# A change to a kernel

A Trainium2 kernel in raw Bass. Each change is traced through the code before it is run; then its result is given, and at the end why.

## The kernel

This version passes the check below.

~~~python
import math
from contextlib import ExitStack
import numpy as np
import concourse.bass as bass
from concourse import mybir
F32, F32R, BF16, U32 = mybir.dt.float32, mybir.dt.float32r, mybir.dt.bfloat16, mybir.dt.uint32
ALU = mybir.AluOpType
ACT = mybir.ActivationFunctionType
AX = mybir.AxisListType
P = 128
EPS = 1e-5
NEG = -3.0e38
PARTS = 3
PART_STEP = (0, 2, 3)
STACKED = ((0, 0, 0, 1, 1, 2), (0, 1, 2, 0, 1, 0))
PRODUCTS = len(STACKED[0])
MAX_ROW = 96
K1, K2 = MAX_ROW, MAX_ROW + PARTS
HPG = 4
BANKFUL = ((4, 1), (3, 1), (2, 2), (1, 4))
UNIT = tuple((blocks, tuple(range(h, h + n))) for blocks, n in BANKFUL for h in range(0, HPG, n))
UNITS = len(UNIT)
ROW_END = tuple(max(u for u in range(UNITS) if UNIT[u][0] == blocks) for blocks in (4, 3, 2, 1))
PV_ORDER = tuple(sorted(range(len(ROW_END)), key=lambda row: ROW_END[row]))
LAG = 22
OUT_STEP = 3
PV_LAG = 6
SLOTS = 6
P_RING = 12
FC1_SLOTS = SLOTS - 1
POOL_CHUNK = 2
H_RING = 4
GATE_RING = 4
def build(nc, x, wqT, wkT, wvT, bq, bk, bv, wpT, bp, wg, alpha, lnwT, lnbT, w1, b1T, w2, b2T, out):
    B, T, C = x.shape
    E, F = w1.shape[0], w1.shape[2]
    D = 8
    H = C // D
    NT = T // P
    NG = H // HPG
    G = B * NG
    NK = F // P
    SCALE = float(D) ** -0.5
    extra = {}
    def at(g, u, *stage):
        extra.setdefault((g, u), []).append(stage)
    for b in range(1, B):
        g = NG * (b - 1)
        at(g, 0, "ln_stats", b)
        at(g, 1, "ln_agg", b)
        at(g, 3, "ln_apply", b)
        at(g + 1, 0, "xnT", b)
        at(g + 1, 3, "q", b)
        for i in range(4):
            at(g + 1, 5 + i, "split", b, 0, i)
        for part in range(PARTS):
            at(g + 1, 10, "stack", b, 0, part)
        at(g + 2, 0, "k", b)
        for i in range(4):
            at(g + 2, 2 + i, "split", b, 1, i)
        for part in range(PARTS):
            at(g + 2, 7, "stack", b, 1, part)
        at(g + 3, 0, "v", b)
    for g in range(G):
        at(g + 1, 0, "max_parts", g)
        at(g + 1, 6, "maxT", g)
        at(*divmod(g * UNITS + LAG + UNITS + PV_LAG, UNITS), "pv_out", g)
        if g < G - 1:
            at(g + OUT_STEP, 9, "oT", g)
        if g % NG == NG - 1:
            b = g // NG
            at(g + OUT_STEP - 1, 0, "residual", b)
            if b < B - 1:
                at(g + OUT_STEP + 1, 3, "onT", b)
                at(g + OUT_STEP + 2, 0, "proj", b)
    for i in range(E // 2):
        at(4 * (i + 1) - 2 * (i % 2), 3, "hidden_bias", i)
    for e in range(E):
        at(18 + e, 7, "scale_w1", e)
    at(0, 4, "init_ones")
    at(0, 5, "init_second")
    at(1, 3, "init_experts")
    ROUTE = (("r_stats1", 9, 7), ("r_agg1", 9, 9), ("r_xf", 10, 4), ("r_stats2", 10, 7), ("r_agg2", 10, 9),
             ("r_z", 11, 4), ("xfT", 14, 3), ("zT", 18, 3),
             ("gate", 20, 3), ("r_top", 20, 6), ("r_exp", 20, 8), ("r_comb", 21, 4), ("combT", 22, 3))
    for name, g, u in ROUTE:
        at(g, u, name, 0)
    MISC = ("xnT", "q", "k", "v", "maxT", "oT", "onT", "proj", "hidden_bias",
            "xfT", "zT", "gate", "combT", "outT")
    schedule, unread = [], []
    def read_misc():
        while unread:
            schedule.append(("read", unread.pop()))
    def add(*stages):
        for s in stages:
            if s[0] in MISC:
                read_misc()
                unread.append(s)
            schedule.append(s)
    add(("ln_stats", 0), ("ln_agg", 0), ("init_zeros",), ("ln_apply", 0), ("xnT", 0), ("q", 0))
    read_misc()
    add(("split", 0, 0, 0), ("stack", 0, 0, 0), ("k", 0), ("split", 0, 0, 1), ("split", 0, 0, 2),
        ("stack", 0, 0, 1))
    read_misc()
    add(("split", 0, 1, 0), ("stack", 0, 1, 0), ("split", 0, 0, 3), ("stack", 0, 0, 2), ("split", 0, 1, 1),
        ("split", 0, 1, 2), ("stack", 0, 1, 1), ("split", 0, 1, 3), ("stack", 0, 1, 2), ("init_v",), ("v", 0))
    for e in range(NG):
        at(G - NG + 2 + e, 3, "split_w1", e)
    END = G * UNITS + LAG
    for n in range(END + PV_LAG + 1):
        read_misc()
        if n == END:
            add(("split_w2", 0), ("fc1", 0))
        if n < G * UNITS:
            add(("pass1", n))
        if 0 <= n - LAG < G * UNITS:
            add(("pass2", n - LAG))
        pg, pu = divmod(n - LAG - PV_LAG, UNITS)
        if 0 <= pg < G and pu in ROW_END:
            add(("pv", pg, ROW_END.index(pu)))
        add(*extra.pop(divmod(n, UNITS), []))
    assert not extra
    AHEAD = {(0, 0): ("r_stats1", "r_agg1"), (1, 0): ("r_xf",), (1, 1): ("r_stats2", "r_agg2"),
             (2, 0): ("xfT",), (2, 1): ("r_z",), (3, 0): ("gate",), (3, 1): ("r_top",), (4, 0): ("zT",),
             (4, 1): ("r_exp",), (5, 0): ("r_comb",), (6, 0): ("combT",)}
    LAST = {(1, 0): ("oT", G - 1), (6, 0): ("onT", B - 1), (8, 0): ("proj", B - 1)}
    for i in range(1, B * E + 2):
        if i < B * E:
            add(("fc1", i))
        if i < E:
            add(("split_w2", i))
            if i + 3 in range(NG, E):
                add(("split_w1", i + 3))
        b, e = divmod(i - 1, E)
        for place in range(2):
            read_misc()
            if (i, place) in LAST:
                add(LAST[i, place])
            if b + 1 < B:
                add(*((r, b + 1) for r in AHEAD.get((e, place), ())))
            if place == 0:
                if i == 1:
                    add(("gates", 0))
                if i < B * E:
                    add(("gates", i))
                if i <= B * E:
                    add(("fc2", i - 1))
        if e == 0 and b > 0:
            add(("outT", b - 1))
    read_misc()
    misc_no = {}
    for s in schedule:
        if s[0] in MISC:
            misc_no[s] = len(misc_no)
    fills = [s for s in schedule if s[0] in ("pass1", "pass2")]
    slot_no = {s: i for i, s in enumerate(fills)}
    first_bank = len(fills) % SLOTS
    split_no = {}
    for s in schedule:
        if s[0] == "split":
            split_no[s] = len(split_no)
    with ExitStack() as ctx:
        def sb(name, shape, dt=F32, life=ctx):
            return life.enter_context(nc.sbuf_tensor(name, shape, dt))
        def sem(name):
            return ctx.enter_context(nc.semaphore(name))
        slots = ctx.enter_context(nc.psum_tensor("slots", [P, SLOTS, 512], F32))
        acc_bank = ctx.enter_context(nc.psum_tensor("acc_bank", [P, 512], F32))
        misc = ctx.enter_context(nc.psum_tensor("misc", [P, 512], F32))
        ident = sb("ident", [P, P])
        ident_b = sb("ident_b", [P, P], BF16)
        causal = sb("causal", [P, HPG, P], BF16)
        minus_half = sb("minus_half", [P, NT])
        euler = sb("euler", [P, NT])
        expert_idi = sb("expert_idi", [P, NT, E], mybir.dt.int32)
        expert_ids = sb("expert_ids", [P, NT, E])
        wqkv_s = sb("wqkv_s", [P, 3, P])
        bqk_s = sb("bqk_s", [P, 2])
        bv_s = sb("bv_s", [P, P])
        wp_s = sb("wp_s", [P, P])
        bp_s = sb("bp_s", [P, P])
        wg_s = sb("wg_s", [P, E])
        alpha_s = sb("alpha_s", [P, E])
        lnw_s = sb("lnw_s", [P, E])
        lnb_s = sb("lnb_s", [P, E])
        b1_s = sb("b1_s", [P, E * NK])
        b2_s = sb("b2_s", [P, E])
        w1_s = sb("w1_s", [P, E, F])
        w2_s = sb("w2_s", [P, E, NK * C])
        xt = sb("xt", [P, B * NT, C])
        stats = sb("stats", [P, NT, 6])
        mean_var = sb("mean_var", [P, NT, 2])
        var_eps = sb("var_eps", [P, NT])
        rstd = sb("rstd", [P, NT])
        xf = sb("xf", [P, NT, C])
        z = sb("z", [P, NT, C])
        xfT = sb("xfT", [P, T])
        zT_hi = sb("zT_hi", [P, 2, T], F32R)
        zT_lo = sb("zT_lo", [P, 2, T], F32R)
        gate_in = sb("gate_in", [P, NT, E])
        top = sb("top", [P, NT, E])
        top_at = sb("top_at", [P, NT, E], U32)
        top_atf = sb("top_atf", [P, NT, 2])
        diff = sb("diff", [P, NT])
        second = sb("second", [P, NT])
        denom = sb("denom", [P, NT])
        gates = sb("gates", [P, NT, 2])
        pick = sb("pick", [P, 2, NT, E])
        comb = sb("comb", [P, 2, NT, E])
        combT = sb("combT", [E, T])
        sumT = sb("sumT", [P, 2, T])
        comb_dram = nc.dram_tensor("comb_dram", [B, E, T], F32, kind="Internal").ap()
        with ExitStack() as attention:
            def sb_a(name, shape, dt=F32):
                return sb(name, shape, dt, attention)
            stack = [list(s) for s in zip(*([sb_a(f"stack_{'qk'[i]}{j}", [P, H, T], BF16) for i in range(2)]
                                            for j in range(2)))]
            v1 = sb_a("v1", [P, 2, NT, H, 32])
            probs = sb_a("probs", [P, P_RING, 512])
            xn = sb_a("xn", [P, NT, C])
            xnT = sb_a("xnT", [P, T])
            qk32 = sb_a("qk32", [P, 2, T])
            parts = sb_a("parts", [P, 2, PARTS, T], BF16)
            row_max = sb_a("row_max", [P, 2, HPG, NT])
            max_parts = sb_a("max_parts", [P, PARTS, NT * HPG], BF16)
            max_rows = sb_a("max_rows", [PARTS * NT * HPG, 2, P], BF16)
            oT = sb_a("oT", [P, 2, T])
            inv_sum = sb_a("inv_sum", [P, NT, HPG])
            on = sb_a("on", [P, NT, C])
            onT = sb_a("onT", [P, T])
        w_parts = [[sb(f"w{i + 1}_{'hi' if not j else 'lo'}", [P, E, F], F32R) for j in range(2)] for i in range(2)]
        hidden = sb("hidden", [P, H_RING, T])
        hidden_hi = sb("hidden_hi", [P, 2, NK, T], F32R)
        hidden_lo = sb("hidden_lo", [P, 2, NK, T], F32R)
        gate_rows = sb("gate_rows", [P, GATE_RING, T])
        scaled = sb("scaled", [P, 2, T])
        s_x = [sem(f"s_x{b}") for b in range(B)]
        s_wqkv, s_wp, s_w1, s_w2, s_small = (sem(n) for n in ("s_wqkv", "s_wp", "s_w1", "s_w2", "s_small"))
        s_pool = sem("s_pool")
        s_ident = sem("s_ident")
        s_vinit = sem("s_vinit")
        s_zero = [sem(f"s_zero{j}") for j in range(2)]
        s_minus = [sem(f"s_minus{j}") for j in range(2)]
        s_ids = sem("s_ids")
        s_ln = sem("s_ln")
        s_stats = sem("s_stats")
        s_var = sem("s_var")
        s_rstd = sem("s_rstd")
        s_xn, s_xf, s_z = sem("s_xn"), sem("s_xf"), sem("s_z")
        s_fill = sem("s_fill")
        s_free = sem("s_free")
        s_split = sem("s_split")
        s_stack = [[sem(f"s_stack_{'qk'[i]}{j}") for j in range(2)] for i in range(2)]
        s_pass1, s_max = sem("s_pass1"), sem("s_max")
        s_pass2, s_exp = sem("s_pass2"), sem("s_exp")
        s_cut, s_pv = sem("s_cut"), sem("s_pv")
        s_mpart = sem("s_mpart")
        s_mrow = [sem(f"s_mrow{j}") for j in range(2)]
        s_pvout = sem("s_pvout")
        s_inv = sem("s_inv")
        s_resid = sem("s_resid")
        s_w1s = sem("s_w1s")
        s_diff, s_second, s_comb = sem("s_diff"), sem("s_second"), sem("s_comb")
        s_w1hi, s_w1lo = sem("s_w1hi"), sem("s_w1lo")
        s_w2hi, s_w2lo = sem("s_w2hi"), sem("s_w2lo")
        s_zhi = sem("s_zhi")
        s_combst = sem("s_combst")
        s_gate = [sem(f"s_gate{j}") for j in range(GATE_RING)]
        s_h, s_gelu = sem("s_h"), sem("s_gelu")
        s_hhi = sem("s_hhi")
        s_hlo, s_hlo_pool = sem("s_hlo"), sem("s_hlo_pool")
        s_y, s_scaled, s_sum = sem("s_y"), sem("s_scaled"), sem("s_sum")
        s_done = sem("s_done")
        s_out = sem("s_out")
        def wait(eng, semaphore, value):
            if value > 0:
                eng.wait_ge(semaphore, value)
        def unit_of(n):
            g, u = divmod(n, UNITS)
            blocks, heads = UNIT[u]
            return g, u, blocks * P, heads
        def columns(n, slot):
            _, _, w, heads = unit_of(n)
            return slots[:, slot, 0:len(heads) * w].rearrange("p (h w) -> p h w", w=w)
        def probs_of(n):
            _, _, w, heads = unit_of(n)
            return probs[:, n % P_RING, 0:len(heads) * w].rearrange("p (h w) -> p h w", w=w)
        def wait_slot(eng, stage):
            i = slot_no[stage]
            if i >= SLOTS:
                kind, n = fills[i - SLOTS]
                wait(eng, s_max if kind == "pass1" else s_exp, n + 1)
            return i % SLOTS
        def wait_filled(eng, stage):
            wait(eng, s_fill, misc_no[stage] + 1)
        def wait_low(eng, j):
            if j >= 0:
                i, k = divmod(j, NK)
                if k == POOL_CHUNK:
                    eng.wait_ge(s_hlo_pool, i + 1)
                else:
                    eng.wait_ge(s_hlo, (NK - 1) * i + k + (k < POOL_CHUNK))
        def adds(i):
            return i - i // E
        def fc1_bank(j):
            return slots[:, (first_bank + j % FC1_SLOTS) % SLOTS, :]
        def fc2_bank(i):
            return acc_bank[:, :] if i % 2 == 0 else slots[:, (first_bank + FC1_SLOTS) % SLOTS, :]
        block = ctx.enter_context(nc.Block())
        def walk(handlers, fills_misc=False):
            for s in schedule:
                if s[0] == "read" and not fills_misc:
                    s = s[1]
                elif s[0] in MISC and not fills_misc:
                    continue
                if s[0] in handlers:
                    handlers[s[0]](*s[1:])
        @block.sync
        def _(sp):
            def load_x(b):
                sp.dma_start(xt[:, NT * b:NT * b + NT, :],
                             x[b].rearrange("(n p) c -> p n c", p=P)).then_inc(s_x[b], 16)
            load_x(0)
            for i, w in enumerate((wqT, wkT, wvT)):
                sp.dma_start(wqkv_s[:, i, :], w).then_inc(s_wqkv, 16)
            for i, v in enumerate((bq, bk)):
                sp.dma_start(bqk_s[:, i:i + 1], v.rearrange("(p a) -> p a", a=1)).then_inc(s_wqkv, 16)
            sp.dma_start(bv_s[:, :], bv.rearrange("(a c) -> a c", a=1).broadcast_to([P, C])).then_inc(s_wqkv, 16)
            load_x(1)
            sp.dma_start(wp_s[:, :], wpT).then_inc(s_wp, 16)
            sp.dma_start(bp_s[:, :], bp.rearrange("(a c) -> a c", a=1).broadcast_to([P, C])).then_inc(s_wp, 16)
            sp.dma_start(w1_s[:, :, :], w1.rearrange("e h f -> h e f")).then_inc(s_w1, 16)
            sp.dma_start(lnw_s[:, :], lnwT).then_inc(s_small, 16)
            sp.dma_start(lnb_s[:, :], lnbT).then_inc(s_small, 16)
            sp.dma_start(b1_s[:, :], b1T).then_inc(s_small, 16)
            sp.dma_start(wg_s[:, :], wg).then_inc(s_small, 16)
            sp.dma_start(b2_s[:, :], b2T).then_inc(s_small, 16)
            sp.dma_start(alpha_s[:, :], alpha.rearrange("(a c) -> a c", a=1).broadcast_to([P, E])).then_inc(s_small, 16)
            def stack_up(b, i, part):
                wait(sp, s_split, split_no[("split", b, i, PART_STEP[part])] + 1)
                wait(sp, s_zero[b % 2], 16 * 2 if b % 2 else i + 1)
                wait(sp, s_pass2, (b - 1) * NG * UNITS)
                for product in range(PRODUCTS):
                    if STACKED[i][product] == part:
                        r = product * D
                        sp.dma_start(stack[i][b % 2][r:r + D, :, :], parts[:, i, part, :])\
                          .then_inc(s_stack[i][b % 2], 16)
                if (b, i, part) == (0, 1, PARTS - 1):
                    sp.dma_start(w2_s[:, :, :].rearrange("p e (k c) -> p (e k) c", c=C),
                                 w2.rearrange("e (k p) h -> p (e k) h", p=P)).then_inc(s_w2, 16)
                    for later in range(2, B):
                        load_x(later)
            def init_second():
                sp.wait_ge(s_zero[0], 2)
                for i in range(2):
                    sp.dma_start(stack[i][1][PRODUCTS * D:MAX_ROW, :, :], stack[i][0][PRODUCTS * D:MAX_ROW, :, :])\
                      .then_inc(s_zero[1], 16)
                sp.wait_ge(s_minus[0], 1)
                sp.dma_start(stack[1][1][MAX_ROW:K2, :, :], stack[1][0][MAX_ROW:K2, :, :]).then_inc(s_minus[1], 16)
            def store_max(g):
                b, hg = divmod(g, NG)
                wait(sp, s_free, misc_no[("maxT", g)] + 1)
                sp.dma_start(stack[0][b % 2][MAX_ROW:K2, HPG * hg:HPG * hg + HPG, :], max_rows[:, g % 2, :])\
                  .then_inc(s_mrow[g % 2], 16)
            def store_comb(b):
                wait(sp, s_free, misc_no[("combT", b)] + 1)
                sp.dma_start(comb_dram[b], combT[:, :]).then_inc(s_combst, 16)
            def load_gates(i):
                b, e = divmod(i, E)
                if i == 0:
                    wait(sp, s_pv, G * NT)
                if e == 0:
                    wait(sp, s_combst, 16 * (b + 1))
                wait(sp, s_scaled, i + 1 - GATE_RING)
                sp.dma_start(gate_rows[:, i % GATE_RING, :], comb_dram[b, e:e + 1, :].broadcast_to([P, T]))\
                  .then_inc(s_gate[i % GATE_RING], 16)
            def store(b):
                wait(sp, s_done, b + 1)
                sp.dma_start(out[b].rearrange("(n p) c -> p n c", p=P),
                             xt[:, NT * b:NT * b + NT, :]).then_inc(s_out, 16)
            walk({"stack": stack_up, "init_second": init_second, "maxT": store_max, "combT": store_comb, "gates": load_gates, "outT": store})
            sp.wait_ge(s_out, 16 * B)
        @block.tensor
        def _(pe):
            def claim(stage):
                wait(pe, s_free, misc_no[stage])
            def transpose_tiles(stage, src):
                for n in range(NT):
                    mm = pe.transpose(misc[:, n * P:n * P + P], src[:, n, :], ident[:, :])
                mm.then_inc(s_fill, 1)
            def turn_xn(b):
                claim(("xnT", b))
                if b == 0:
                    pe.wait_ge(s_ident, 1)
                wait(pe, s_xn, b + 1)
                transpose_tiles(("xnT", b), xn)
            def project(b, i, name):
                claim((name, b))
                pe.wait_ge(s_wqkv, 16 * 6)
                pe.matmul(misc[:, :], wqkv_s[:, i, :], xnT[:, :], start=True, stop=True).then_inc(s_fill, 1)
            def project_v(b):
                claim(("v", b))
                for n in range(NT):
                    mm = pe.matmul(misc[:, n * P:n * P + P], xnT[:, n * P:n * P + P], wqkv_s[:, 2, :],
                                   start=True, stop=True)
                mm.then_inc(s_fill, 1)
            def pass1(n):
                g, u, w, heads = unit_of(n)
                b, hg = divmod(g, NG)
                slot = wait_slot(pe, ("pass1", n))
                if n % (NG * UNITS) == 0:
                    for i in range(2):
                        pe.wait_ge(s_stack[i][b % 2], 16 * PRODUCTS * (b // 2 + 1))
                cols = columns(n, slot)
                blk = w // P - 1
                q, k = stack[0][b % 2], stack[1][b % 2]
                pe.matmul(cols[:, :, w - P:w], ident_b[:, :], causal[:, 0:len(heads), :],
                          start=True, stop=False, skip_group_check=True)
                for i, h in enumerate(heads):
                    hh = HPG * hg + h
                    mm = pe.matmul(cols[:, i, :], q[0:K1, hh, blk * P:blk * P + P], k[0:K1, hh, 0:w],
                                   start=False, stop=True, skip_group_check=True)
                mm.then_inc(s_pass1, 1)
            def pass2(n):
                g, u, w, heads = unit_of(n)
                b, hg = divmod(g, NG)
                slot = wait_slot(pe, ("pass2", n))
                if n % (NG * UNITS) == 0 and b < 2:
                    pe.wait_ge(s_minus[b], 16 if b else 1)
                if u == 0:
                    pe.wait_ge(s_mrow[g % 2], 16 * (g // 2 + 1))
                cols = columns(n, slot)
                blk = NT - w // P
                q, k = stack[0][b % 2], stack[1][b % 2]
                for i, h in enumerate(heads):
                    hh = HPG * hg + h
                    mm = pe.matmul(cols[:, i, :], k[0:K2, hh, blk * P:blk * P + P], q[0:K2, hh, blk * P:T],
                                   start=True, stop=True)
                mm.then_inc(s_pass2, 1)
            def pv(g, row):
                b, hg = divmod(g, NG)
                last = g * UNITS + ROW_END[row]
                wait(pe, s_cut, last + 1)
                if row == 0:
                    wait(pe, s_pvout, g)
                    wait(pe, s_free, misc_no[("v", b)] + 1)
                for h in range(HPG):
                    u = next(u for u in range(UNITS) if UNIT[u][0] == NT - row and h in UNIT[u][1])
                    p = probs_of(g * UNITS + u)[:, h - UNIT[u][1][0], :]
                    mm = pe.matmul(acc_bank[32 * h:32 * h + 32, row * P:T], v1[:, b % 2, row, HPG * hg + h, :],
                                   p, start=(row == 0), stop=(row == PV_ORDER[-1]), tile_position=(0, 32 * h))
                mm.then_inc(s_pv, 1)
            def turn_max(g):
                claim(("maxT", g))
                wait(pe, s_mpart, 4 * (g + 1))
                pe.transpose(misc[:, :].bitcast(BF16)[0:PARTS * NT * HPG, 0:P],
                             max_parts[:, :, :].rearrange("p a m -> p (a m)"), ident_b[:, :]).then_inc(s_fill, 1)
            def turn_o(g):
                claim(("oT", g))
                wait(pe, s_pvout, g + 1)
                for n in range(NT):
                    mm = pe.transpose(misc[:, n * P:n * P + P], oT[:, g % 2, n * P:n * P + P], ident[:, :])
                mm.then_inc(s_fill, 1)
            def turn_on(b):
                claim(("onT", b))
                transpose_tiles(("onT", b), on)
            def project_out(b):
                claim(("proj", b))
                pe.wait_ge(s_wp, 32)
                for n in range(NT):
                    mm = pe.matmul(misc[:, n * P:n * P + P], onT[:, n * P:n * P + P], wp_s[:, :],
                                   start=True, stop=True)
                mm.then_inc(s_fill, 1)
            def hidden_bias(pair):
                claim(("hidden_bias", pair))
                pe.wait_ge(s_w1, 16)
                pe.wait_ge(s_small, 16 * 6)
                for e in range(2 * pair, 2 * pair + 2):
                    for k in range(NK):
                        i = e * NK + k
                        mm = pe.matmul(misc[:, i:i + 1], w1_s[:, e, k * P:k * P + P], lnb_s[:, e:e + 1],
                                       start=True, stop=True)
                mm.then_inc(s_fill, 1)
            def turn_xf(b):
                claim(("xfT", b))
                wait(pe, s_xf, b + 1)
                transpose_tiles(("xfT", b), xf)
            def turn_z(b):
                claim(("zT", b))
                wait(pe, s_z, b + 1)
                transpose_tiles(("zT", b), z)
            def gate(b):
                claim(("gate", b))
                for n in range(NT):
                    mm = pe.matmul(misc[:, n * E:n * E + E], xfT[:, n * P:n * P + P], wg_s[:, :],
                                   start=True, stop=True)
                mm.then_inc(s_fill, 1)
            def turn_comb(b):
                claim(("combT", b))
                wait(pe, s_comb, b + 1)
                for n in range(NT):
                    mm = pe.transpose(misc[0:E, n * P:n * P + P], comb[:, b % 2, n, :], ident[:, :])
                mm.then_inc(s_fill, 1)
            def three_passes(dst, w_hi, w_lo, m_hi, m_lo, first, last):
                pe.matmul(dst, w_hi, m_hi, start=first, stop=False)
                pe.matmul(dst, w_hi, m_lo, start=False, stop=False)
                return pe.matmul(dst, w_lo, m_hi, start=False, stop=last)
            def fc1(i):
                b, e = divmod(i, E)
                if b == 0:
                    wait(pe, s_w1lo, e + 1)
                if e == 0:
                    wait(pe, s_free, misc_no[("zT", b)] + 1)
                w_hi, w_lo = w_parts[0]
                for k in range(NK):
                    j = i * NK + k
                    if j < FC1_SLOTS:
                        wait(pe, s_exp, G * UNITS - SLOTS + j + 1)
                    wait(pe, s_gelu, j + 1 - FC1_SLOTS)
                    three_passes(fc1_bank(j), w_hi[:, e, k * P:k * P + P], w_lo[:, e, k * P:k * P + P],
                                 zT_hi[:, b % 2, :], zT_lo[:, b % 2, :], True, True).then_inc(s_h, 1)
            def fc2(i):
                e = i % E
                if i == 0:
                    wait(pe, s_pvout, G)
                if i < E:
                    wait(pe, s_w2lo, i + 1)
                wait(pe, s_scaled, i - 1)
                w_hi, w_lo = w_parts[1]
                for k in range(NK):
                    wait_low(pe, NK * i + k)
                    mm = three_passes(fc2_bank(i), w_hi[:, e, k * C:k * C + C], w_lo[:, e, k * C:k * C + C],
                                      hidden_hi[:, i % 2, k, :], hidden_lo[:, i % 2, k, :], k == 0, k == NK - 1)
                mm.then_inc(s_y, 1)
            def turn_out(b):
                claim(("outT", b))
                wait(pe, s_sum, adds(E * b + E - 1))
                for n in range(NT):
                    mm = pe.transpose(misc[:, n * P:n * P + P], sumT[:, b % 2, n * P:n * P + P], ident[:, :])
                mm.then_inc(s_fill, 1)
            walk({"xnT": turn_xn, "q": lambda b: project(b, 0, "q"), "k": lambda b: project(b, 1, "k"),
                  "v": project_v, "pass1": pass1, "pass2": pass2, "pv": pv, "maxT": turn_max, "oT": turn_o,
                  "onT": turn_on, "proj": project_out, "hidden_bias": hidden_bias, "xfT": turn_xf,
                  "zT": turn_z, "gate": gate, "combT": turn_comb, "fc1": fc1, "fc2": fc2,
                  "outT": turn_out}, fills_misc=True)
        @block.scalar
        def _(act):
            def copy_misc(stage, dst):
                wait_filled(act, stage)
                act.activation(dst, misc[:, :], ACT.Copy).then_inc(s_free, 1)
            def turn_xn(b):
                copy_misc(("xnT", b), xnT[:, :])
            def biased(b, i, name):
                wait_filled(act, (name, b))
                if b > 0:
                    wait(act, s_split, split_no[("split", b - 1, i, 3)] + 1)
                act.activation(qk32[:, i, :], misc[:, :], ACT.Identity, bias=bqk_s[:, i:i + 1]).then_inc(s_free, 1)
            def split(b, i, step):
                if step == 0 and b > 0:
                    act.wait_ge(s_stack[i][(b - 1) % 2], 16 * PRODUCTS * ((b - 1) // 2 + 1))
                if step == 0:
                    wait(act, s_free, misc_no[(("q", b), ("k", b))[i]] + 1)
                if step % 2 == 0:
                    wait(act, s_split, split_no[("split", b, i, step)])
                    act.activation(parts[:, i, step // 2, :], qk32[:, i, :], ACT.Copy).then_inc(s_split, 1)
            def pass2(n):
                slot = slot_no[("pass2", n)] % SLOTS
                wait(act, s_pass2, n + 1)
                if n >= P_RING:
                    old_g, old_u = divmod(n - P_RING, UNITS)
                    row = NT - UNIT[old_u][0]
                    wait(act, s_pv, NT * old_g + PV_ORDER.index(row) + 1)
                act.activation(probs_of(n), columns(n, slot), ACT.Exp, scale=SCALE).then_inc(s_exp, 1)
            def pv_out(g):
                wait(act, s_pv, NT * (g + 1))
                if g >= 2:
                    wait(act, s_fill, misc_no[("oT", g - 2)] + 1)
                act.activation(oT[:, g % 2, :], acc_bank[:, :], ACT.Copy).then_inc(s_pvout, 1)
            def split_w1(e):
                if e == 0:
                    wait(act, s_pass2, (G - NG) * UNITS)
                wait(act, s_w1s, e + 1)
                act.activation(w_parts[0][0][:, e, :], w1_s[:, e, :], ACT.Copy).then_inc(s_w1hi, 1)
            def split_w2(e):
                if e == 0:
                    wait(act, s_pass2, G * UNITS)
                    act.wait_ge(s_w2, 16)
                act.activation(w_parts[1][0][:, e, :], w2_s[:, e, :], ACT.Copy).then_inc(s_w2hi, 1)
            def turn_z(b):
                wait_filled(act, ("zT", b))
                if b >= 2:
                    wait(act, s_h, NK * E * (b - 1))
                act.activation(zT_hi[:, b % 2, :], misc[:, :], ACT.Copy).then_inc(s_zhi, 1)
            def fc1(i):
                b, e = divmod(i, E)
                if i == 0:
                    wait(act, s_pv, G * NT)
                wait(act, s_y, i - 1)
                for k in range(NK):
                    j = i * NK + k
                    wait(act, s_h, j + 1)
                    wait_low(act, j - H_RING)
                    if k % 2 == 0:
                        act.activation(hidden_hi[:, i % 2, k, :], fc1_bank(j), ACT.Gelu_apprx_tanh,
                                       bias=b1_s[:, e * NK + k:e * NK + k + 1])
                    act.activation(hidden[:, j % H_RING, :], fc1_bank(j), ACT.Gelu_apprx_tanh,
                                   bias=b1_s[:, e * NK + k:e * NK + k + 1]).then_inc(s_gelu, 1)
            def turn_comb(b):
                wait_filled(act, ("combT", b))
                wait(act, s_combst, 16 * b)
                act.activation(combT[:, :], misc[0:E, :], ACT.Copy).then_inc(s_free, 1)
            walk({"xnT": turn_xn, "q": lambda b: biased(b, 0, "q"), "k": lambda b: biased(b, 1, "k"),
                  "split": split, "pass2": pass2, "pv_out": pv_out, "onT": lambda b: copy_misc(("onT", b), onT[:, :]),
                  "xfT": lambda b: copy_misc(("xfT", b), xfT[:, :]),
                  "zT": turn_z, "split_w1": split_w1, "split_w2": split_w2,
                  "combT": turn_comb, "fc1": fc1})
        @block.vector
        def _(dve):
            chain = [0]
            def link(ins):
                ins.then_inc(s_ln, 1)
                chain[0] += 1
                dve.wait_ge(s_ln, chain[0])
            stats_no, variance_no = [0], [0]
            def variance(src):
                for n in range(NT):
                    last = dve.bn_stats(stats[:, n, :], src[:, n, :])
                last.then_inc(s_stats, 1)
                stats_no[0] += 1
            def aggregate(*_):
                dve.wait_ge(s_stats, stats_no[0])
                for n in range(NT):
                    last = dve.bn_aggr(mean_var[:, n, :], stats[:, n, :])
                link(last)
                dve.tensor_scalar(var_eps[:, :], mean_var[:, :, 1], EPS, None, ALU.add).then_inc(s_var, 1)
                variance_no[0] += 1
            def normalise(dst, src):
                wait(dve, s_rstd, variance_no[0])
                for n in range(NT):
                    last = dve.tensor_scalar(dst[:, n, :], src[:, n, :], mean_var[:, n, 0:1], rstd[:, n:n + 1],
                                             ALU.subtract, ALU.mult)
                return last
            def ln_stats(b):
                dve.wait_ge(s_x[b], 16)
                variance(xt[:, NT * b:NT * b + NT, :])
            def ln_apply(b):
                if b > 0:
                    wait_filled(dve, ("xnT", b - 1))
                normalise(xn, xt[:, NT * b:NT * b + NT, :]).then_inc(s_xn, 1)
            def split(b, i, step):
                if step % 2 == 1 and b == 0:
                    wait(dve, s_split, split_no[("split", b, i, step)])
                    dst = qk32[:, i, :] if step == 1 else parts[:, i, 2, :]
                    dve.tensor_tensor(dst, qk32[:, i, :], parts[:, i, step // 2, :], ALU.subtract)\
                       .then_inc(s_split, 1)
            def put_v(b):
                wait_filled(dve, ("v", b))
                if b == 0:
                    dve.wait_ge(s_vinit, 1)
                wait(dve, s_pv, (b - 1) * NG * NT)
                dve.tensor_tensor(v1[:, b % 2, :, :, 0:D],
                                  misc[:, :].rearrange("p (n h d) -> p n h d", h=H, d=D),
                                  bv_s[:, :].rearrange("p (a h d) -> p a h d", a=1, h=H)
                                  .broadcast_to([P, NT, H, D]), ALU.add).then_inc(s_free, 1)
            def pass1(n):
                g, u, w, heads = unit_of(n)
                slot = slot_no[("pass1", n)] % SLOTS
                wait(dve, s_pass1, n + 1)
                if u == 0 and g >= 2:
                    wait(dve, s_mpart, 4 * (g - 1))
                dve.tensor_reduce(row_max[:, g % 2, heads[0]:heads[-1] + 1, w // P - 1], columns(n, slot), AX.X, ALU.max)\
                   .then_inc(s_max, 1)
            def turn_max(g):
                wait_filled(dve, ("maxT", g))
                if g >= 2:
                    dve.wait_ge(s_mrow[g % 2], 16 * (g // 2))
                dve.tensor_copy(max_rows[:, g % 2, :], misc[:, :].bitcast(BF16)[0:PARTS * NT * HPG, 0:P])\
                   .then_inc(s_free, 1)
            def turn_o(g):
                b, hg = divmod(g, NG)
                wait_filled(dve, ("oT", g))
                o = misc[:, :].rearrange("p (n h d) -> p n h d", h=HPG, d=32)
                dve.reciprocal(inv_sum[:, :, :], o[:, :, :, D]).then_inc(s_inv, 1)
                dve.wait_ge(s_inv, g + 1)
                if hg == 0 and b > 0:
                    wait_filled(dve, ("onT", b - 1))
                dst = on[:, :, HPG * D * hg:HPG * D * (hg + 1)].rearrange("p n (h d) -> p n h d", d=D)
                scale = inv_sum[:, :, :].rearrange("p n (h a) -> p n h a", a=1).broadcast_to([P, NT, HPG, D])
                dve.tensor_tensor(dst, o[:, :, :, 0:D], scale, ALU.mult).then_inc(s_free, 1)
            def project_out(b):
                wait_filled(dve, ("proj", b))
                wait(dve, s_resid, b + 1)
                tile = xt[:, NT * b:NT * b + NT, :]
                dve.tensor_tensor(tile, misc[:, :].rearrange("p (n c) -> p n c", c=C), tile, ALU.add)\
                   .then_inc(s_free, 1)
            def hidden_bias(pair):
                wait_filled(dve, ("hidden_bias", pair))
                cols = slice(2 * NK * pair, 2 * NK * (pair + 1))
                dve.tensor_tensor(b1_s[:, cols], misc[:, cols], b1_s[:, cols], ALU.add).then_inc(s_free, 1)
            def scale_w1(e):
                wait(dve, s_free, misc_no[("hidden_bias", e // 2)] + 1)
                dve.tensor_scalar(w1_s[:, e, :], w1_s[:, e, :], lnw_s[:, e:e + 1], None, ALU.mult)\
                   .then_inc(s_w1s, 1)
            def stats1(b):
                wait(dve, s_free, misc_no[("proj", b)] + 1)
                variance(xt[:, NT * b:NT * b + NT, :])
            def make_xf(b):
                if b > 0:
                    wait_filled(dve, ("xfT", b - 1))
                normalise(xf, xt[:, NT * b:NT * b + NT, :]).then_inc(s_xf, 1)
            def stats2(b):
                dve.wait_ge(s_xf, b + 1)
                variance(xf)
            def make_z(b):
                if b > 0:
                    wait_filled(dve, ("zT", b - 1))
                normalise(z, xf).then_inc(s_z, 1)
            def gate(b):
                wait_filled(dve, ("gate", b))
                dve.tensor_copy(gate_in[:, :, :], misc[:, 0:NT * E].rearrange("p (n e) -> p n e", e=E))\
                   .then_inc(s_free, 1)
            def top_two(b):
                wait(dve, s_free, misc_no[("gate", b)] + 1)
                for n in range(NT):
                    last = dve.max(top[:, n, :], gate_in[:, n, :])
                link(last)
                for n in range(NT):
                    last = dve.max_index(top_at[:, n, :], top[:, n, :], gate_in[:, n, :])
                link(last)
                if b == 0:
                    dve.wait_ge(s_ids, 1)
                wait(dve, s_second, b)
                dve.tensor_tensor(diff[:, :], top[:, :, 1], top[:, :, 0], ALU.subtract).then_inc(s_diff, 1)
                link(dve.tensor_copy(top_atf[:, :, :], top_at[:, :, 0:2]))
                for j in range(2):
                    last = dve.tensor_tensor(pick[:, j, :, :], expert_ids[:, :, :],
                                             top_atf[:, :, j:j + 1].broadcast_to([P, NT, E]), ALU.is_equal)
                link(last)
            def combine(b):
                wait(dve, s_second, b + 1)
                link(dve.tensor_scalar(denom[:, :], second[:, :], 1.0, None, ALU.add))
                link(dve.reciprocal(gates[:, :, 0], denom[:, :]))
                link(dve.tensor_tensor(gates[:, :, 1], gates[:, :, 0], second[:, :], ALU.mult))
                for j in range(2):
                    last = dve.tensor_tensor(pick[:, j, :, :], pick[:, j, :, :],
                                             gates[:, :, j:j + 1].broadcast_to([P, NT, E]), ALU.mult)
                link(last)
                link(dve.tensor_tensor(pick[:, 0, :, :], pick[:, 0, :, :], pick[:, 1, :, :], ALU.add))
                dve.tensor_tensor(comb[:, b % 2, :, :], pick[:, 0, :, :],
                                  alpha_s[:, :].rearrange("p (a e) -> p a e", a=1).broadcast_to([P, NT, E]),
                                  ALU.mult).then_inc(s_comb, 1)
            def turn_z(b):
                wait(dve, s_zhi, b + 1)
                dve.tensor_tensor(zT_lo[:, b % 2, :], misc[:, :], zT_hi[:, b % 2, :].bitcast(F32), ALU.subtract)\
                   .then_inc(s_free, 1)
            def fc1(i):
                wait(dve, s_y, i - 1)
                for k in range(NK):
                    if k == POOL_CHUNK:
                        continue
                    j = i * NK + k
                    wait(dve, s_gelu, j + 1)
                    if k % 2 == 1:
                        dve.tensor_copy(hidden_hi[:, i % 2, k, :], hidden[:, j % H_RING, :]).then_inc(s_hhi, 1)
                        dve.wait_ge(s_hhi, (j + 1) // 2)
                    dve.tensor_tensor(hidden_lo[:, i % 2, k, :], hidden[:, j % H_RING, :],
                                      hidden_hi[:, i % 2, k, :].bitcast(F32), ALU.subtract).then_inc(s_hlo, 1)
            def fc2(i):
                b, e = divmod(i, E)
                wait(dve, s_y, i + 1)
                dve.wait_ge(s_gate[i % GATE_RING], 16 * (i // GATE_RING + 1))
                if e == 0:
                    dst = sumT[:, b % 2, :]
                    if b >= 2:
                        wait_filled(dve, ("outT", b - 2))
                else:
                    dst = scaled[:, i % 2, :]
                    wait(dve, s_sum, adds(i - 2))
                dve.scalar_tensor_tensor(dst, fc2_bank(i), b2_s[:, e:e + 1], gate_rows[:, i % GATE_RING, :],
                                         ALU.add, ALU.mult).then_inc(s_scaled, 1)
            def turn_out(b):
                wait_filled(dve, ("outT", b))
                tile = xt[:, NT * b:NT * b + NT, :]
                dve.tensor_tensor(tile, misc[:, :].rearrange("p (n c) -> p n c", c=C), tile, ALU.add)\
                   .then_inc(s_done, 1)
                dve.sem_inc(s_free, 1)
            walk({"ln_stats": ln_stats, "ln_apply": ln_apply, "split": split, "v": put_v, "pass1": pass1, "maxT": turn_max,
                  "oT": turn_o, "proj": project_out, "hidden_bias": hidden_bias, "scale_w1": scale_w1, "r_stats1": stats1,
                  "ln_agg": aggregate, "r_agg1": aggregate, "r_agg2": aggregate, "r_stats2": stats2, "r_xf": make_xf, "r_z": make_z, "gate": gate, "r_top": top_two, "r_comb": combine,
                  "zT": turn_z, "fc1": fc1, "fc2": fc2, "outT": turn_out})
        @block.gpsimd
        def _(pool):
            steps = [0]
            def link(ins):
                ins.then_inc(s_pool, 1)
                steps[0] += 1
                pool.wait_ge(s_pool, steps[0])
            link(pool.memset(minus_half[:, :], -0.5))
            link(pool.memset(euler[:, :], math.e))
            link(pool.memset(ident[:, :], 0.0))
            link(pool.affine_select(out=ident[:, :], in_=ident[:, :], compare_op=ALU.not_equal, fill=1.0,
                                    base=0, pattern=[[-1, P]], channel_multiplier=1))
            link(pool.tensor_copy(ident_b[:, :], ident[:, :]))
            link(pool.memset(causal[:, :, :], 0.0))
            pool.affine_select(out=causal[:, :, :], in_=causal[:, :, :], compare_op=ALU.is_ge, fill=NEG,
                               base=0, pattern=[[0, HPG], [-1, P]], channel_multiplier=1).then_inc(s_ident, 1)
            variance_no = [0]
            def rsqrt(*_):
                variance_no[0] += 1
                wait(pool, s_var, variance_no[0])
                pool.tensor_tensor(rstd[:, :], var_eps[:, :], minus_half[:, :], ALU.pow).then_inc(s_rstd, 1)
            def second_gate(b):
                wait(pool, s_diff, b + 1)
                pool.tensor_tensor(second[:, :], euler[:, :], diff[:, :], ALU.pow).then_inc(s_second, 1)
            def init_v(*_):
                link(pool.memset(v1[:, :, :, :, :].rearrange("p i n h d -> p (i n h) d"), 0.0))
                pool.memset(v1[:, :, :, :, D:D + 1].rearrange("p i n h d -> p (i n h) d"), 1.0).then_inc(s_vinit, 1)
                pool.wait_ge(s_vinit, 1)
            def init_zeros():
                pool.wait_ge(s_rstd, 1)
                for i in range(2):
                    pool.memset(stack[i][0][0:MAX_ROW, :, :].bitcast(F32), 0.0).then_inc(s_zero[0], 1)
                    pool.wait_ge(s_zero[0], i + 1)
            def init_ones():
                minus_ones = float(np.array([0xBF80BF80], np.uint32).view(np.float32)[0])
                pool.wait_ge(s_rstd, 2)
                pool.memset(stack[1][0][MAX_ROW:K2, :, :].bitcast(F32), minus_ones).then_inc(s_minus[0], 1)
                pool.wait_ge(s_minus[0], 1)
            def init_experts():
                link(pool.iota(expert_idi[:, :, :], pattern=[[0, NT], [1, E]], base=0, channel_multiplier=0))
                pool.tensor_copy(expert_ids[:, :, :], expert_idi[:, :, :]).then_inc(s_ids, 1)
            def split(b, i, step):
                if step % 2 == 1 and b > 0:
                    wait(pool, s_split, split_no[("split", b, i, step)])
                    dst = qk32[:, i, :] if step == 1 else parts[:, i, 2, :]
                    pool.tensor_tensor(dst, qk32[:, i, :], parts[:, i, step // 2, :], ALU.subtract)\
                        .then_inc(s_split, 1)
            def pass2(n):
                g, u, w, heads = unit_of(n)
                wait(pool, s_exp, n + 1)
                diag = probs_of(n)[:, :, 0:P]
                pool.affine_select(out=diag, in_=diag, compare_op=ALU.is_ge, fill=0.0, base=0,
                                   pattern=[[0, len(heads)], [1, P]], channel_multiplier=-1).then_inc(s_cut, 1)
            def split_max(g):
                wait(pool, s_max, UNITS * (g + 1))
                if g > 0:
                    wait_filled(pool, ("maxT", g - 1))
                source = row_max[:, g % 2, :, :].rearrange("p h n -> p (h n)")
                for step in range(4):
                    part = max_parts[:, (step + 1) // 2, :]
                    if step % 2 == 0:
                        ins = pool.tensor_copy(part, source)
                    else:
                        dst = source if step == 1 else part
                        ins = pool.tensor_tensor(dst, source, max_parts[:, step // 2, :], ALU.subtract)
                    ins.then_inc(s_mpart, 1)
                    pool.wait_ge(s_mpart, 4 * g + step + 1)
            def residual(b):
                wait(pool, s_xn, b + 1)
                pool.wait_ge(s_wp, 32)
                tile = xt[:, NT * b:NT * b + NT, :]
                pool.tensor_tensor(tile, tile, bp_s[:, :].rearrange("p (a c) -> p a c", a=1)
                                   .broadcast_to([P, NT, C]), ALU.add).then_inc(s_resid, 1)
            def low_w(e, i, source, high, low):
                wait(pool, high, e + 1)
                pool.tensor_tensor(w_parts[i][1][:, e, :], source[:, e, :], w_parts[i][0][:, e, :].bitcast(F32),
                                   ALU.subtract).then_inc(low, 1)
            def split_w1(e):
                low_w(e, 0, w1_s, s_w1hi, s_w1lo)
            def split_w2(e):
                low_w(e, 1, w2_s, s_w2hi, s_w2lo)
            def fc1(i):
                wait(pool, s_y, i - 1)
                j = i * NK + POOL_CHUNK
                wait(pool, s_gelu, j + 1)
                pool.tensor_tensor(hidden_lo[:, i % 2, POOL_CHUNK, :], hidden[:, j % H_RING, :],
                                   hidden_hi[:, i % 2, POOL_CHUNK, :].bitcast(F32), ALU.subtract)\
                    .then_inc(s_hlo_pool, 1)
            def fc2(i):
                b, e = divmod(i, E)
                if e > 0:
                    wait(pool, s_scaled, i + 1)
                    wait(pool, s_sum, adds(i - 1))
                    pool.tensor_tensor(sumT[:, b % 2, :], sumT[:, b % 2, :], scaled[:, i % 2, :], ALU.add)\
                        .then_inc(s_sum, 1)
            walk({"split_w1": split_w1, "split_w2": split_w2, "fc1": fc1, "fc2": fc2, "ln_agg": rsqrt, "r_agg1": rsqrt, "r_agg2": rsqrt, "init_v": init_v, "r_exp": second_gate,
                  "init_zeros": init_zeros, "init_ones": init_ones, "init_experts": init_experts, "split": split, "pass2": pass2, "max_parts": split_max,
                  "residual": residual})
NAMES = ("x", "wqT", "wkT", "wvT", "bq", "bk", "bv", "wpT", "bp", "wg", "alpha", "lnwT", "lnbT",
         "w1", "b1T", "w2", "b2T")
def kernel(L0_attn_x, L0_attn_W_qkv, L0_attn_b_qkv, L0_attn_W_proj, L0_attn_b_proj, L0_ffn_Wg, L0_ffn_alpha,
           L0_ffn_ln_w, L0_ffn_ln_b, L0_ffn_fc1_w, L0_ffn_fc1_b, L0_ffn_fc2_w, L0_ffn_fc2_b):
    import numpy as _np
    import concourse.bacc as _bacc
    from concourse import mybir as _mybir
    from concourse.bass_utils import run_bass_kernel_spmd as _run
    w_qkv, b_qkv = _np.asarray(L0_attn_W_qkv), _np.asarray(L0_attn_b_qkv)
    C = w_qkv.shape[1]
    E, F = _np.shape(L0_ffn_fc1_b)
    b1 = _np.asarray(L0_ffn_fc1_b).reshape(E, F // C, C).transpose(2, 0, 1).reshape(C, E * (F // C))
    wq, wk = (w_qkv[i * C:i * C + C].reshape(16, C // 16, C).transpose(1, 0, 2).reshape(C, C) for i in range(2))
    bq, bk = (b_qkv[i * C:i * C + C].reshape(16, C // 16).T.reshape(C) for i in range(2))
    values = (
        L0_attn_x, wq.T, wk.T, w_qkv[2 * C:3 * C].T, bq, bk, b_qkv[2 * C:3 * C],
        _np.asarray(L0_attn_W_proj).T, L0_attn_b_proj, L0_ffn_Wg, L0_ffn_alpha,
        _np.asarray(L0_ffn_ln_w).T, _np.asarray(L0_ffn_ln_b).T, L0_ffn_fc1_w, b1, L0_ffn_fc2_w, _np.asarray(L0_ffn_fc2_b).T,
    )
    nc = _bacc.Bacc("TRN2", target_bir_lowering=False, num_devices=1)
    arrays, args = {}, []
    for name, value in zip(NAMES, values):
        a = _np.ascontiguousarray(value)
        arrays[f"in_{name}"] = a
        args.append(nc.dram_tensor(f"in_{name}", a.shape, _mybir.dt.from_np(a.dtype), kind="ExternalInput").ap())
    out = nc.dram_tensor("out", arrays["in_x"].shape, _mybir.dt.float32, kind="ExternalOutput").ap()
    build(nc, *args, out)
    r = _run(nc, [arrays], core_ids=[0])
    return r.results[0]["out"]
~~~

## The check

Each version is built for the chip and then run in the instruction-level simulator with its race detector on. The run must end, and the outputs must be finite and agree with the reference within bounds. A version can fail by a data race, a semaphore race, a deadlock, NaN or inf, wrong values, a read of memory that it has not written, or a refusal by the build. The simulator fills memory that was never written with NaN and refuses most reads of bytes that still belong to an earlier tile.

## Change 1, to the kernel above

~~~diff
--- before.py
+++ after.py
@@ -46,20 +46,20 @@
         extra.setdefault((g, u), []).append(stage)
     for b in range(1, B):
         g = NG * (b - 1)
-        at(g, 0, "ln_stats", b)
-        at(g, 1, "ln_agg", b)
-        at(g, 3, "ln_apply", b)
-        at(g + 1, 0, "xnT", b)
-        at(g + 1, 3, "q", b)
+        at(g, 9, "ln_stats", b)
+        at(g, 10, "ln_agg", b)
+        at(g + 1, 0, "ln_apply", b)
+        at(g + 1, 3, "xnT", b)
+        at(g + 2, 0, "q", b)
         for i in range(4):
-            at(g + 1, 5 + i, "split", b, 0, i)
+            at(g + 2, 2 + i, "split", b, 0, i)
         for part in range(PARTS):
-            at(g + 1, 10, "stack", b, 0, part)
-        at(g + 2, 0, "k", b)
+            at(g + 2, 6, "stack", b, 0, part)
+        at(g + 2, 3, "k", b)
         for i in range(4):
-            at(g + 2, 2 + i, "split", b, 1, i)
+            at(g + 2, 6 + i, "split", b, 1, i)
         for part in range(PARTS):
-            at(g + 2, 7, "stack", b, 1, part)
+            at(g + 2, 10, "stack", b, 1, part)
         at(g + 3, 0, "v", b)
     for g in range(G):
         at(g + 1, 0, "max_parts", g)
@@ -74,15 +74,15 @@
                 at(g + OUT_STEP + 1, 3, "onT", b)
                 at(g + OUT_STEP + 2, 0, "proj", b)
     for i in range(E // 2):
-        at(4 * (i + 1) - 2 * (i % 2), 3, "hidden_bias", i)
+        at(4 * (i // 2 + 1) + i % 2, 3 * (1 - i % 2), "hidden_bias", i)
     for e in range(E):
-        at(18 + e, 7, "scale_w1", e)
+        at(18 + e, 10, "scale_w1", e)
     at(0, 4, "init_ones")
     at(0, 5, "init_second")
     at(1, 3, "init_experts")
-    ROUTE = (("r_stats1", 9, 7), ("r_agg1", 9, 9), ("r_xf", 10, 4), ("r_stats2", 10, 7), ("r_agg2", 10, 9),
-             ("r_z", 11, 4), ("xfT", 14, 3), ("zT", 18, 3),
-             ("gate", 20, 3), ("r_top", 20, 6), ("r_exp", 20, 8), ("r_comb", 21, 4), ("combT", 22, 3))
+    ROUTE = (("r_stats1", 9, 9), ("r_agg1", 9, 10), ("r_xf", 10, 1), ("r_stats2", 10, 9), ("r_agg2", 10, 10),
+             ("r_z", 11, 1), ("xfT", 12, 3), ("zT", 13, 0),
+             ("gate", 16, 3), ("r_top", 16, 9), ("r_exp", 17, 0), ("r_comb", 17, 9), ("combT", 20, 3))
     for name, g, u in ROUTE:
         at(g, u, name, 0)
     MISC = ("xnT", "q", "k", "v", "maxT", "oT", "onT", "proj", "hidden_bias",
~~~

### Trace

1. Hunks, in order.
 - Hunk 1, per-batch stages for b ≥ 1, with g = NG*(b-1). `ln_stats` goes from (g,0) to (g,9), `ln_agg` from (g,1) to (g,10), `ln_apply` from (g,3) to (g+1,0), `xnT` from (g+1,0) to (g+1,3) and `q` from (g+1,3) to (g+2,0). The q splits go to (g+2,2..5), the q stacks to (g+2,6), `k` to (g+2,3), the k splits to (g+2,6..9) and the k stacks to (g+2,10). Touched, among others: `stats`, `mean_var`, `var_eps`, `rstd`, `xn`, `xnT`, `qk32`, `parts`, `stack`, the misc bank; `s_stats`, `s_var`, `s_rstd`, `s_split`, `s_stack`, `s_free`, `s_fill`.
 - Hunk 2a, `hidden_bias` places. Touched: misc bank, `w1_s`, `b1_s`.
 - Hunk 2b, `scale_w1` from unit 7 to unit 10. Touched: `w1_s`, `s_w1s`.
 - Hunk 2c, the `ROUTE` table for batch 0. Touched: the layer-norm scratch, `xf`, `z`, `xfT`, `zT_hi`, `zT_lo`, gating buffers, misc bank.
 - The lines `at(0, 4, "init_ones")`, `at(0, 5, "init_second")`, `at(1, 3, "init_experts")` stand between these, unaltered.

2. Numbers. `BANKFUL` gives 4 + 4 + 2 + 1 = 11 units, so UNITS = 11 with u from 0 to 10. `NG` is 4 given 16 heads of width 8 and HPG = 4. Every engine runs `walk` over the single list `schedule`, so each engine's program follows that list. A wait can hang if the increments it needs lie later in the list than the waiter, or behind it on its own engine, or depend, through other engines, on something that does. That is the test for each moved stage.

3. Q and K chain, b = 1 (g = 0). `q` sits at (2,0) and is read at the next `read_misc`, the start of (2,1); splits run at 2, 3, 4, 5. `k` at (2,3) is read at (2,4). Question: can the k read damage q data in mid-split? It writes `qk32[:, i, :]` with i = 1, and the q splits touch i = 0 only. The k splits start at (2,6), after q's step 3 at (2,5), and `wait(act, s_split, split_no[...])` counts in list order. The order holds.

4. Stacks, middle batch b = 3 (g = 8). The q stacks at (10,6) wait for `PART_STEP` up to 3, met by the split at (10,5); the k stacks at (10,10) follow the split at (10,9). `wait(sp, s_pass2, (b - 1) * NG * UNITS)` asks for 88 units; unit 87 is issued at n = 87 + 22 = 109, which is (9,10), earlier in the list. `pass1` of batch 3 begins at n = 132, which is (12,0), after both. No late producer here.

5. `xnT` and `v`. `xnT` at (g+1,3) overwrites the SBUF copy last read by `v` of the previous batch at (g-1,0). ScalarE copies only after `wait_filled` for the new transpose, which follows that `v` on TensorE; the Trainium skill's TensorE page says matmuls complete in program order. The `v` stage at (g+3,0) did not move.

6. Shared layer-norm scratch. Could a `ln_*` triple fall between a route pair? Batch 3 uses (8,9), (8,10), (9,0); batch 4 starts at (12,9) if there is one. The route uses (9,9), (9,10), (10,1), then (10,9), (10,10), (11,1). The triples do not interleave, so `mean_var` and `rstd` always belong to the next `normalise`.

7. Who else depends on the moved producers? The one producer of `s_rstd` is Pool's
 `pool.tensor_tensor(rstd[:, :], var_eps[:, :], minus_half[:, :], ALU.pow).then_inc(s_rstd, 1)`,
 bound to `ln_agg`, `r_agg1` and `r_agg2`. Its waiters are `normalise` on VectorE, `init_zeros` with `pool.wait_ge(s_rstd, 1)`, and `init_ones` with `pool.wait_ge(s_rstd, 2)`.
 - `init_zeros` comes in the prologue after `("ln_agg", 0)`: the value is 1 by then, so it is met.
 - `init_ones` stays at (0,4) and needs 2.

8. Run Pool's program by hand. Prologue: constants, `rsqrt` for ("ln_agg", 0) raising `s_rstd` to 1, `init_zeros`, `init_v`. Batch 0's odd splits are VectorE's, since Pool takes them only for `b > 0`. Main loop, n = 0 to 3: no `pass2` yet (n - LAG is negative) and no Pool stage in the extras. At n = 4 the extra `init_ones` comes up and Pool executes `pool.wait_ge(s_rstd, 2)`.
 Before the change, ("ln_agg", 1) stood at (0,1), so the second `rsqrt` had already been issued on Pool. Now it stands at (g,10) = (0,10), n = 10, behind `init_ones` in Pool's own stream.

9. Can anything else bring the count to 2? `r_agg1` for batch 0 is at (9,10) and every later one is further on, all on Pool too. VectorE's `aggregate` for batch 1 can run and raise `s_var` to 2, but Pool, standing at the wait, never reaches the `rsqrt` that consumes it. No other line increments `s_rstd`. Pool's wait is therefore on an instruction behind itself in one in-order stream. It can never be met, on any timing.

10. Consequences. Pool stays at n = 4: `s_minus[0]` remains 0, so SP stops in `init_second` and TensorE's first `pass2` stops at `pe.wait_ge(s_minus[b], 16 if b else 1)`. VectorE stops at `ln_apply` for batch 1, where `wait(dve, s_rstd, variance_no[0])` wants 2. The output is never stored and `sp.wait_ge(s_out, 16 * B)` is never passed.

11. Remaining places, briefly. With E = 8, `hidden_bias` lands on (4,3), (5,0), (8,3), (9,0), all before the first `scale_w1` at (18,10), so it reads unscaled `w1_s`; `scale_w1` also waits for the bias read through `s_free`. Batch 0's `proj` is at (8,0) and is read before (9,9), so `r_stats1` has its data. `xfT` (12,3) follows `r_xf` (10,1); `zT` (13,0) follows `r_z` (11,1) and writes buffers allocated outside the `attention` scope. `gate` (16,3), `r_top` (16,9), `r_exp` (17,0), `r_comb` (17,9) and `combT` (20,3) keep their order. None shows a second fault.

12. Weighing. The data moves keep their orderings and add no operand or buffer. The unmoved `init_ones` is tied by a count to the moved `ln_agg` of batch 1, and the cycle lies within one engine. It is met at n = 4, before any `pass2` and before any value could be compared. The forecast is a hang: Pool waiting for an `s_rstd` increment that only a later Pool instruction makes.

Verdict before the run: it deadlocks (chance of passing: 2 in 100).

### Result

The version deadlocked.

~~~text
DeadlockException: Deadlock detected!
simulate(): machine quiescent with 40 timeline(s) still parked — deadlock:
  core 0 I-104: parked on SemWait { wait: SyncWait { sync_type: semaphore, id: 118, ant_name: Some("s_minus0"), wait_mode: sem_ge_imm, wait_value: Some(1), wait_reg: None }, receive_overhead_ns: 0 }
  core 0 I-11407: parked on SemWait { wait: SyncWait { sync_type: semaphore, id: 124, ant_name: Some("s_rstd"), wait_mode: sem_ge_imm, wait_value: Some(2), wait_reg: None }, receive_overhead_ns: 35 }
  core 0 I-606: parked on SemWait { wait: SyncWait { sync_type: semaphore, id: 125, ant_name: Some("s_xn"), wait_mode: sem_ge_imm, wait_value: Some(2), wait_reg: None }, receive_overhead_ns: 29 }
  core 0 I-6309: parked on SemWait { wait: SyncWait { sync_type: semaphore, id: 128, ant_name: Some("s_fill"), wait_mode: sem_ge_imm, wait_value: Some(5), wait_reg: None }, receive_overhead_ns: 8 }
[cut]
~~~

## Trying a fix

Step 9 found this fault. I-11407 is parked on `s_rstd` at 2: Pool's wait in `init_ones` at (0,4), ahead of its own `rsqrt` for `ln_agg` at (0,10). I-104, wanting `s_minus0` at 1, and I-606, wanting `s_xn` at 2, follow from it. The remaining parked timelines are cut. The repair must place `init_ones` behind that `rsqrt`.

~~~diff
--- before.py
+++ after.py
@@ -78,6 +78,6 @@
     for e in range(E):
         at(18 + e, 10, "scale_w1", e)
-    at(0, 4, "init_ones")
-    at(0, 5, "init_second")
+    at(0, 10, "init_ones")
+    at(1, 0, "init_second")
     at(1, 3, "init_experts")
     ROUTE = (("r_stats1", 9, 9), ("r_agg1", 9, 10), ("r_xf", 10, 1), ("r_stats2", 10, 9), ("r_agg2", 10, 10),
~~~

The batch loop appends `ln_agg` to (0,10) before this line appends `init_ones`, so Pool issues the second `rsqrt` first and its count of 2 can be met. `init_second` follows at (1,0), ahead of SP's first `maxT` store after (1,6). The first `pass2`, at n = 22, still comes later. No buffer or count is added. The remaining risk is a later fault in the moved route stages that the early hang hid; their orderings recount well. Chance of passing: 90 in 100.

The patched version passed the check.

The run confirms that `init_ones` behind Pool's second `rsqrt` ends the cycle, in the simulator only and not on a chip. The patch cures it but keeps the memset, which reads no `rstd`, behind the second `rsqrt`; it gives up the early places (0,4) and (0,5). Moving `init_second` was not tested alone. "The remaining parked timelines are cut" is false of I-6309, which is printed. The line for I-11407 names no engine, and VectorE's `ln_apply` for batch 1 waits for the same count of `s_rstd`; that Pool is parked in `init_ones` follows from the code, not from that line alone. The try's "must" is too strong: by reading, a wait for 1 in `init_ones` would also end the cycle.

## Why change 1 failed

The rule comes from the code: an engine's wait for a count must come after enough increments that its own program makes, where no other engine makes them. Before the change, `ln_agg` of batch 1 at (0,1) put the second `rsqrt` ahead of `init_ones`. A chip would hang too (not run); the debugging-hangs page of the Trainium skill names unsatisfiable semaphore waits as a cause.

The trace in hindsight. The forecast was right, by the true cause; steps 8 and 9 decided it. One clause of step 10 is false: TensorE does not stop at its first `pass2`, which is at n = 22. Batch 1's `xnT` at (1,3), n = 14, comes first in its program, and it stops there, waiting for `s_xn` to reach 2. Recounted: 4 + 4 + 2 + 1 = 11 units; `s_pass2` threshold (3 - 1) * 4 * 11 = 88; unit 87 at n = 109, which is (9,10). Step 11 rests on E = 8, whose shape is not printed. The patched version passed with the other moved stages in place, so no fault in the orderings of steps 3 to 6 and 11 showed in the simulator; no run tested those hunks alone.

To carry over. When a schedule stage that increments a counting semaphore is moved, list every wait on that semaphore, with a literal or a computed count, including waits in stages the diff leaves alone. Check that the increments each wait needs neither come after it in its own engine's program nor depend, through other engines, on something that does.
